# A change to a kernel

A Trainium2 kernel in Tile. Each change is traced through the code before it is run; then its result is given, and at the end why.

## The inputs

From the reference program:

~~~python
kernel_name = 'mk_decoder_postln_d2_seqx_r4_07ccd0'
~~~

The reference program's inputs, by name, type and shape:

~~~text
x: float32 [16, 128, 256]
ctx_1024: float32 [16, 128, 256]
mask_Bx1x1xS2_if1: int32 [16, 1, 1, 128]
L0_attn_c_attn_w: float32 [768, 256]
L0_attn_c_attn_b: float32 [768]
L0_attn_q2l_w: float32 [32, 16]
L0_attn_q2l_b: float32 [32]
L0_attn_kv2l_w: float32 [32, 16]
L0_attn_kv2l_b: float32 [32]
L0_attn_l2o_w: float32 [16, 32]
L0_attn_l2o_b: float32 [16]
L0_attn_wqk_w: float32 [32, 32]
L0_attn_wqk_b: float32 [32]
L0_attn_cproj_w: float32 [256, 256]
L0_attn_cproj_b: float32 [256]
L0_xattn_Wq: float32 [256, 256]
L0_xattn_bq: float32 [256]
L0_xattn_Wk: float32 [256, 256]
L0_xattn_bk: float32 [256]
L0_xattn_Wv: float32 [256, 256]
L0_xattn_bv: float32 [256]
L0_xattn_ln_gamma: float32 [256]
L0_xattn_ln_beta: float32 [256]
L0_ffn_w_gate: float32 [704, 256]
L0_ffn_w_up: float32 [704, 256]
L0_ffn_w_down: float32 [256, 704]
L1_attn_w_attn: float32 [512, 256]
L1_attn_b_attn: float32 [512]
L1_attn_w_k2: float32 [256, 256]
L1_attn_b_k2: float32 [256]
L1_attn_w_proj: float32 [256, 256]
L1_attn_b_proj: float32 [256]
L1_xattn_Wq: float32 [256, 256]
L1_xattn_bq: float32 [256]
L1_xattn_Wk: float32 [256, 256]
L1_xattn_bk: float32 [256]
L1_xattn_Wv: float32 [256, 256]
L1_xattn_bv: float32 [256]
L1_xattn_Wo: float32 [256, 256]
L1_xattn_bo: float32 [256]
L1_xattn_W1: float32 [256, 1024]
L1_xattn_b1: float32 [1024]
L1_xattn_W2: float32 [1024, 256]
L1_xattn_b2: float32 [256]
L1_xattn_g1: float32 [256]
L1_xattn_be1: float32 [256]
L1_xattn_g2: float32 [256]
L1_xattn_be2: float32 [256]
L1_ffn_weight: float32 [256, 256]
L1_ffn_bias: float32 [256]
~~~

## The kernel

This version passes the check below. Parts that the changes do not touch are left out, as marked.

~~~python
from contextlib import ExitStack
import concourse.bass as bass
import concourse.tile as tile
from concourse import mybir
from concourse.masks import make_causal_mask, make_identity
from concourse._compat import with_exitstack
F32 = mybir.dt.float32
BF16 = mybir.dt.bfloat16
I32 = mybir.dt.int32
U32 = mybir.dt.uint32
AF = mybir.ActivationFunctionType
ALU = mybir.AluOpType
AX = mybir.AxisListType
B, T, D, H, HD, LAT = 16, 128, 256, 16, 16, 32
P = 128
NS = 4
W3 = 3 * 4
VW = HD + 1
FF = 704
# ... lines 20 to 33 stand in the diff
        out[name] = slice(at, at + n)
        at += n
    return out, at
COL, NCOL = _places(COLS)
# ... lines 38 to 44 stand in the diff
    ("w_x0q", (P, 2, D)), ("w_x0kv", (P, 2, 2 * D)),
    ("w_gate", (P, NFC, D)), ("w_up", (P, NFC, D)), ("w_down", (P, 2, FF)),
    ("w_a1qk", (P, 2, 2 * 512)), ("w_a1k2", (P, 2, 512)), ("w_a1p", (P, 2, D)),
    ("w_x1q", (P, 2, 512)), ("w_x1k", (P, 2, 512)), ("w_x1v", (P, 2, H * VW)), ("w_x1o", (P, 2, D)),
    ("w_1", (P, 2, HID)), ("w_2", (P, 8, D)),
    ("w_f1", (P, 2, D)),
]
class Clock:
# ... lines 53 to 65 left out
    def run(self, eng, out, ins, cost, after=0.0):
        at = self.free[eng]
        k = self.key(out)
        for by, when in (self.wrote.get(k, (eng, 0.0)), self.read.get(k, (eng, 0.0))):
            at = max(at, when + 0.06 if by != eng else 0.0)
        for i in ins:
            by, when = self.wrote.get(self.key(i), (eng, 0.0))
            at = max(at, when + 0.06 if by != eng or eng == "GP" else 0.0)
# ... lines 74 to 79 left out
    def load(self, out, size, small=False):
        self.free["Q"] += size * P / (0.2e6 if not small else 0.1e6)
        self.wrote[self.key(out)] = ("Q", self.free["Q"])
# ... lines 83 to 89 left out
class Timed:
# ... lines 91 to 94 left out
    def fill(self, out, ins):
        bank = self._c.fresh.pop(Clock.key(out), None)
        if bank is None or self.filler is None:
            return
        lhsT, rhs = self.filler
        cost = 512 / 2400.0 * 1.04
        for _ in range(int(0.7 * self._c.wait(out, ins) / cost)):
            self._c.run("PE", bank, (), cost, 0.17)
            self._e.matmul(bank, lhsT=lhsT, rhs=rhs, start=True, stop=True)
    def _cost(self, op, out, ins, silu=False):
        n = max([_cols(out)] + [_cols(i) for i in ins])
        if self._n == "PE":
            lhsT, rhs = ins
            full = lhsT.dtype == F32
            cols = _cols(rhs)
# ... lines 110 to 151 left out
def decoder_kernel(ctx: ExitStack, tc: tile.TileContext, a: dict, out: bass.AP):
    nc = tc.nc
    clock = Clock()
    V, S, PE, GP = (
        Timed(clock, n, e) for n, e in (("V", nc.vector), ("S", nc.scalar), ("PE", nc.tensor), ("GP", nc.gpsimd))
    )
    const = ctx.enter_context(tc.tile_pool(name="const", bufs=1))
    own = ctx.enter_context(tc.tile_pool(name="own", bufs=1))
    wk = ctx.enter_context(tc.tile_pool(name="wk", bufs=2))
# ... lines 161 to 164 left out
    def load(name, queue, shape=None, src=None):
        w[name] = const.tile(list(shape or a[name].shape), F32, tag=name, name=name)
        queue.dma_start(out=w[name], in_=a[name] if src is None else src)
        clock.load(w[name], 4 * _cols(w[name]))
    def load_heads(name, at=0, n=H, queue=nc.sync):
        if name not in w:
            w[name] = const.tile([P, 2, a[name].shape[2] // 2], F32, tag=name, name=name)
        src = a[name][:, :, 32 * at : 32 * (at + n)].rearrange("p k (h d) -> p k h d", d=32)
        for kc in range(2):
            queue.dma_start(
                out=w[name][:, kc, HD * at : HD * (at + n)].rearrange("p (h d) -> p h d", d=HD),
                in_=src[:, kc, :, :HD],
            )
            clock.load(w[name], 4 * HD * n, True)
    incoming = {}
# ... lines 180 to 196 stand in the diff
    for name in ("w_q2l", "w_q2l_p"):
        load(name, nc.scalar)
    for name in ("cosT", "sinT"):
        load(name, nc.sync)
    raw_v = raw(wk, "e", (P, 2, D), a["w_qkv"][:, :, 2 * D :], nc.scalar, bufs=8)
    raw_l2o = raw(own, "D0", (P, 4 * VW), a["w_l2o"], nc.sync)
    for name in ("w_kv2l", "w_kv2l_p", "w_wqk"):
        load(name, nc.sync)
    rows = const.tile([P, NROW], F32, tag="rows", name="rows")
    nc.gpsimd.dma_start(out=rows, in_=a["rows"].partition_broadcast(P))
    clock.load(rows, 4 * NROW)
    load_input(1)
# ... lines 209 to 219 stand in the diff
    load("w_cproj", nc.sync)
    for name in ("w_x0kv", "w_x0q", "blk"):
        load(name, nc.sync)
    cols = w["cols"]
    def col(name, i=0):
        s = COL[name].start + i
        return cols[:, s : s + 1]
    def row(name):
        return rows[:, ROW[name]]
    ident = const.tile([P, P], F32, tag="ident", name="ident")
# ... lines 230 to 234 left out
    GP.memset(cm, 0.0)
    nc.gpsimd.affine_select(
        out=cm, in_=cm, compare_op=ALU.is_ge, fill=-1e30, base=0, pattern=[[-1, P]], channel_multiplier=1
    )
    GP.tensor_copy(causal, cm)
    strict = const.tile([P, P], F32, tag="strict", name="strict")
    GP.memset(strict, 1.0)
    nc.gpsimd.affine_select(
        out=strict, in_=strict, compare_op=ALU.is_gt, fill=0.0, base=0, pattern=[[1, P]], channel_multiplier=-1
# ... lines 244 to 270 stand in the diff
            parity[:, o : o + 1], ident.rearrange("p (g o d) -> p o g d", o=2, d=HD)[:, o], AX.XY, ALU.add
        )
    GP.tensor_scalar(parity_half, parity, 0.5, None, ALU.mult)
    ones3 = const.tile([P, P], BF16, tag="ones3", name="ones3")
    GP.memset(ones3, 1.0)
# ... lines 276 to 287 stand in the diff
        return turns[name] % n
    rings = {}
    def ring(pool, tag, bufs, shape, dtype, name):
        t = pool.tile(shape, dtype, tag=tag, name=name, bufs=bufs)
        held = rings.setdefault(tag, [])
        if len(held) >= bufs:
            old = min(held, key=clock.done)
            held.remove(old)
            clock.read[Clock.key(t)] = ("", clock.done(old))
        held.append(t)
        return t
    def psum(pool, tag, shape, name, dtype=F32):
        t = ring(pool, tag, 4, [P, 512], F32, "ps_" + name)
        clock.fresh[Clock.key(t)] = t[:, :]
# ... lines 302 to 307 left out
        if len(shape) == 2:
            v = v.rearrange("p (a b) -> p a b", b=shape[1])
        elif len(shape) == 3:
            v = v.rearrange("p (a b c) -> p a b c", b=shape[1], c=shape[2])
        return v
    def bank(shape, name, dtype=F32):
        return psum(ps_p, "p", shape, name, dtype)
    def work(tag, bufs, shape, name, dtype=F32):
        return ring(wk, tag, bufs, shape, dtype, name)
    def mine(s, tag, shape, name, dtype=F32):
# ... lines 318 to 323 stand in the diff
        mv = small(2, "bnmv", f"mv_{name}")
        V.bn_aggr(mv, st)
        ve = small(1, "ve", f"ve_{name}")
        GP.tensor_scalar(ve, mv[:, 1:2], EPS, None, ALU.add)
        r = small(1, "rstd", f"rstd_{name}")
        GP.tensor_tensor(r, ve, half, ALU.pow)
        return mv[:, 0:1], r
    def layernorm(dst, h, name):
# ... lines 332 to 335 left out
        S.activation(dst, h, AF.Identity, bias=mr, scale=r)
# ... lines 337 to 341 left out
    xs = {}
    def new_x(b, s, name):
        k = turn(f"x{s}", 2)
        return mine(s, f"x{k}_", [P, D], f"x_{name}_{b}")
    def transposed(src, n_chunks, dst, name):
        for c0 in range(0, n_chunks, 4):
            n = min(4, n_chunks - c0)
            t = bank((n, P), f"tr_{name}_{c0}")
# ... lines 350 to 372 stand in the diff
        def begin(ss, transposed_):
            for r in range(4):
                if masked is None:
                    PE.matmul(
                        ss[r], lhsT=ident_b, rhs=causal.unsqueeze(1).to_broadcast([P, 4, P]), start=True, stop=False
                    )
# ... lines 379 to 395 left out
        left = [small(16, "left", f"left{i}_{name}").rearrange("p (r c) -> p r c", c=4) for i in range(2)]
# ... lines 397 to 420 left out
        for r in range(4):
            e.append(work("e", 8, [P, 4, P], f"e_{name}_{r}"))
            S.activation(e[r], st[r], AF.Exp)
            if masked is None:
                GP.affine_select(
                    out=e[r], in_=e[r], compare_op=ALU.is_ge, fill=0.0, base=0, pattern=[[0, 4], [1, P]],
                    channel_multiplier=-1,
# ... lines 428 to 442 left out
        for c in range(4):
            PE.transpose(t[:, c * P : (c + 1) * P], ys[:, c, :], ident)
        no = 2 if pairs else 1
        t = t.rearrange("p (o n d) -> p o n d", o=no, d=32)
        ri = small(16, "ri", f"ri_{name}").rearrange("p (o n d) -> p o n d", o=no, d=1)
        V.reciprocal(ri, t[:, :, :, HD : HD + 1])
        y = mine(s, "y", [P, D], f"y_{name}")
        V.tensor_tensor(
            y.rearrange("p (n o d) -> p o n d", o=no, d=HD), t[:, :, :, :HD],
# ... lines 452 to 458 stand in the diff
    def features(y, s, name):
        yield "PE", "p", y
# ... lines 461 to 471 stand in the diff
    def to_grid(dst, src, n, size, top, least, magic, low, name):
        width = n * size
        s3 = src.rearrange("p (n s) -> p n s", s=size)
        am, sc, rc = (small(n, k, f"{k}_{name}", 2) for k in ("am", "sc", "rc"))
        V.tensor_reduce(am, s3, AX.X, ALU.max, apply_absolute_value=True)
        V.tensor_scalar(sc, am, 1.0 / top, least, ALU.mult, ALU.max)
        V.reciprocal(rc, sc)
# ... lines 479 to 487 left out
        if low is None:
            ab = work("ft", 1, [P, width], f"ft_{name}")
            S.activation(ab, xn, AF.Abs)
            V.scalar_tensor_tensor(xn, ab, -(2.0**-23), xn, ALU.mult, ALU.add)
        V.tensor_tensor(xn, xn, st, ALU.add)
        V.tensor_tensor(xn, xn, st, ALU.subtract)
        V.tensor_tensor(
            dst.rearrange("p (n s) -> p n s", s=size), x3, sc.unsqueeze(2).to_broadcast([P, n, size]), ALU.mult
        )
    def fp4(dst, src, width, name):
        to_grid(dst, src, width // 16, 16, 6.0, 1e-12, 1.5 * 2.0**22, 1.0 - 2.0**-23, name)
# ... lines 499 to 505 stand in the diff
        for kc in range(2):
            for oc in range(2):
                PE.transpose(t[:, 2 * kc + oc, :], raw_v[:, kc, oc * P : (oc + 1) * P], ident)
        vT = work("e", 8, [P, 4, P], "fold_vT")
        S.copy(vT, t)
        yield "PE", "p"
        t = bank((P,), "fold_k")
        PE.transpose(t, w["w_kv2l"], ident)
# ... lines 514 to 517 left out
        PE.matmul(p, lhsT=kT, rhs=raw_l2o, start=True, stop=True)
# ... lines 519 to 523 left out
        for kc in range(2):
            p = bank((H * VW,), f"fold_w{kc}")
            for oc in range(2):
                PE.matmul(
                    p[:, oc * 8 * VW : (oc + 1) * 8 * VW], lhsT=vT[:, 2 * kc + oc, :], rhs=m, start=True, stop=True
                )
            S.copy(wv[:, kc, :], p)
# ... lines 531 to 537 stand in the diff
                at = (2 * oc + i) * 4 * VW
                PE.matmul(
# ... lines 540 to 574 stand in the diff
        k = mine(s, "C", [P, 4, P], f"k0_{b}")
        rot = mine(s, "D", [P, 4, P], f"rot_{b}")
        for what, at, dst in (("q2l", 0, rot), ("kv2l", 2, k)):
            yield "PE", "p2", qk
            ps = [bank((4, P), f"lat{i}_{what}_{b}") for i in range(2)]
            for i in range(2):
# ... lines 581 to 588 left out
            for half_ in range(2):
                for i, (bias, tab) in enumerate(((what, cos), (what + "_p", sin))):
                    V.scalar_tensor_tensor(
                        ro[i][:, half_::2, :], ps[half_][:, i::2, :], col(bias), tab, ALU.add, ALU.mult
                    )
            GP.tensor_tensor(dst, ro[0], ro[1], ALU.add)
        yield "PE", "p", rot
        p = bank((4, P), f"qfk_{b}")
        PE.matmul(p, lhsT=w["w_wqk"], rhs=rot, start=True, stop=True)
# ... lines 598 to 613 stand in the diff
        t = mine(s, "ctx", [P, 2, P], f"ctx_{name}_{b}")
        nc.sync.dma_start(out=t, in_=a["ctxT"][:, :, b * T : (b + 1) * T])
        clock.wrote[clock.key(t)] = ("Q", max(clock.free["PE"], clock.free["Q"]) + 2.5)
        return t
# ... lines 618 to 627 stand in the diff
        for c in range(2):
            PE.matmul(
                p2[:, c, :], lhsT=kv[:, c * P : (c + 1) * P], rhs=kv[:, D + c * P : D + (c + 1) * P],
                start=True, stop=True,
            )
# ... lines 633 to 642 stand in the diff
            PE.matmul(p3[:, c, :], lhsT=qT[:, c, :], rhs=bd[:, c, :], start=True, stop=True)
# ... lines 644 to 650 stand in the diff
    gu = const.tile([P, 2, 2, FF], F32, tag="gu", name="gu")
    down = const.tile([P, NFC, D], F32, tag="down", name="qw_down")
    wf = const.tile([P, 2, D], F32, tag="qw_f1", name="qw_f1")
    def quantised_weights():
        yield ("V",)
        downs = []
        for which, name in enumerate(("w_gate", "w_up")):
            for t, i, j in raws[name]:
# ... lines 659 to 661 left out
                p = bank((4, P), f"wt_{name}_{j}")
                for jj in range(2):
                    for kc in range(2):
                        PE.transpose(p[:, 2 * kc + jj, :], q[:, jj * D + kc * P : jj * D + (kc + 1) * P], ident)
                n = min(2 * P, FF - j * P)
                for kc in range(2):
                    S.copy(
                        gu[:, which, kc, j * P : j * P + n],
# ... lines 670 to 690 stand in the diff
        for j in range(2):
            q = work("t2", 3, [P, D], f"raw_f1_{j}")
            nc.sync.dma_start(out=q, in_=a["w_f1"][:, j, :])
            yield ("V",)
            fp6(q, q, D, f"wf1_{j}")
            yield "PE", "p"
            transposed(q, 2, wf[:, :, j * P : (j + 1) * P], f"wf1_{j}")
    def l0_ffn(b, s):
# ... lines 699 to 701 left out
        qT = yield from features(q, s, f"xq_{b}")
        h = mine(s, "A", [P, FF], f"hh_{b}")
        w2 = FF // 2
        for j in range(2):
            cs = slice(j * w2, (j + 1) * w2)
            yield "PE", "p2", qT
            pg, pu = (bank((w2,), f"{n}_{b}_{j}") for n in ("pg", "pu"))
            for which, p in enumerate((pg, pu)):
                for kc in range(2):
                    PE.matmul(p, lhsT=qT[:, kc, :], rhs=gu[:, which, kc, cs], start=(kc == 0), stop=(kc == 1))
            si = work("silu", 1, [P, w2], f"silu_{b}_{j}")
            S.activation(si, pg, AF.Silu)
            V.tensor_tensor(h[:, cs], si, pu, ALU.mult)
# ... lines 715 to 741 stand in the diff
        qa = mine(s, "A", [P, 2, P], f"a1qa_{b}")
# ... lines 743 to 758 stand in the diff
                ALU.mult, ALU.add,
            )
        v = values(s, f"a1_{b}")
# ... lines 762 to 768 stand in the diff
        V.tensor_tensor(
            er[: P - 1, :, 0:4:3, :], ahead[: P - 1, :].rearrange("p (n o d) -> p n o d", o=2, d=HD),
            y[: P - 1, :].rearrange("p (n o d) -> p n o d", o=2, d=HD), ALU.subtract,
        )
        ss = quad(f"ma_{b}")
        rs = [slice(32 * r, 32 * r + 32) for r in range(4)]
# ... lines 775 to 778 left out
        for r in range(4):
# ... lines 780 to 782 left out
            else:
                S.copy(m[r], ss[r])
                GP.affine_select(
                    out=m[r], in_=m[r], compare_op=ALU.is_gt, fill=0.0, base=0, pattern=[[0, 4], [1, P]],
                    channel_multiplier=-1,
# ... lines 788 to 790 left out
        for i in range(2):
# ... lines 792 to 794 left out
                        p[32 * j : 32 * j + 32, i, :],
                        lhsT=er[: P - 1, 4 * i + j, 2 * o : 2 * o + 2, :].rearrange("p o d -> p (o d)"),
                        rhs=m[j][: P - 1, 2 * o + i, :], start=(o == 0), stop=False,
                    )
            PE.matmul(p[:, i, :], lhsT=y[:, i * P : (i + 1) * P], rhs=ident, start=False, stop=True)
        release("e", m)
# ... lines 801 to 807 stand in the diff
        mi = work("mi", 2, [P, P], f"mi_{b}", I32)
        nc.sync.dma_start(out=mi, in_=a["mask"][:, b * T : (b + 1) * T].partition_broadcast(P))
        q = mine(s, "B", [P, 2, P], f"x1q_{b}")
        k = mine(s, "C", [P, 4, P], f"x1k_{b}")
        yield "PE", "p", ctx_
        mb = work("mb", 2, [P, P], f"mb_{b}")
        V.tensor_scalar(mb, mi, 0.0, None, ALU.not_equal)
# ... lines 815 to 840 stand in the diff
        for i in range(2):
# ... lines 842 to 856 stand in the diff
        yield from layernorm_affine(z, h, "g2", xb, f"x1j_{b}")
        xs[b] = new_x(b, s, "x1")
# ... lines 859 to 869 stand in the diff
    def stages(b, s):
        ctx_ = context(b, s, "")
        yield from l0_attn(b, s)
        yield from l0_xattn(b, s, ctx_)
        yield from l0_ffn(b, s)
        yield from l1_attn(b, s)
        yield from l1_xattn(b, s, ctx_)
        yield from l1_ffn(b, s)
# ... lines 878 to 881 left out
    def release(name, tiles):
        if name == "place":
            name = f"place{NS - 1}"
        at = max(clock.done(t) for t in tiles)
        free[name].extend([at] * (B if name in ("gu", "wv") else 1))
    class Run:
        def __init__(self, age, gen, need):
            self.age, self.gen, self.need, self.ready = age, gen, need, 0.0
        def start(self):
            at = clock.free[self.need[0]]
            tiles = [clock.wrote.get(clock.key(n), ("", 0.0))[1] + 0.06 for n in self.need[1:] if not isinstance(n, str)]
            at = max([at] + (tiles or [self.ready]))
            for n in self.need[1:]:
                if not isinstance(n, str):
                    continue
                if n == "quad" or n[0] == "p" and n in ("p", "p2"):
                    held = sorted(clock.done(t) for t in rings.get("s" if n == "quad" else "p", []))
                    k = 4 if n == "quad" else int(n[1:] or 1)
                    if len(held) == 4:
                        at = max(at, held[k - 1])
                elif not free[n]:
                    return None
                else:
                    at = max(at, min(free[n]))
            return at
        def step(self):
            for n in self.need[1:]:
                if isinstance(n, str) and n in free:
                    free[n].remove(min(free[n]))
            clock.last = 0.0
            self.need = next(self.gen, None)
            self.ready = clock.last
# ... lines 914 to 920 stand in the diff
        for name in ("w_x1q", "w_x1k"):
            load_heads(name)
        for name in ("w_x1v", "w_x1o", "w_1", "w_2"):
            load(name, nc.sync)
        runs = [Run(-1, fold_values(), ("PE",)), Run(0.5, quantised_weights(), ("V",))]
        runs += [Run(b, stages(b, b % NS), ("PE", f"place{b % NS}")) for b in range(B)]
        while runs:
            able = [(r.start(), r.age, r) for r in runs]
            able = [r for r in able if r[0] is not None]
            first = min(r[0] for r in able)
# ... lines 931 to 934 left out
def _arrays(i):
# ... lines 936 to 939 left out
    def heads32(m):
        o = np.zeros((H, 32) + m.shape[1:], f)
        o[:, :HD] = m.reshape((H, HD) + m.shape[1:])
        return o.reshape((512,) + m.shape[1:])
# ... lines 944 to 949 left out
    def ones17(m, one):
        o = np.full(m.shape[:-1] + (H, VW), one, f)
        o[..., :HD] = m.reshape(m.shape[:-1] + (H, HD))
        return o.reshape(m.shape[:-1] + (H * VW,))
    swap = np.arange(LAT) ^ 1
    L0 = {k[8:]: v for k, v in i.items() if k.startswith("L0_attn_")}
    X0 = {k[9:]: v for k, v in i.items() if k.startswith("L0_xattn_")}
    A1 = {k[8:]: v for k, v in i.items() if k.startswith("L1_attn_")}
    X1 = {k[9:]: v for k, v in i.items() if k.startswith("L1_xattn_")}
    inv = (f(1.0) / f(10000.0) ** (np.arange(0, LAT, 2, dtype=f) / f(LAT))).astype(f)
    ang = np.repeat(np.outer(np.arange(T, dtype=f), inv).astype(f), 2, axis=-1)
    sign = np.where(np.arange(LAT) % 2 == 0, f(-1), f(1))
# ... lines 962 to 987 stand in the diff
        return split(o)
    l2o = np.zeros((LAT, VW), f)
    l2o[:, :HD] = L0["l2o_w"].T
    wa = A1["w_attn"]
    out = {
        "xT": split(i["x"].reshape(-1, D).T), "x": i["x"], "ctxT": split(i["ctx_1024"].reshape(-1, D).T),
# ... lines 994 to 1000 stand in the diff
        "w_wqk": diag(L0["wqk_w"].T, 4), "w_l2o": diag(l2o, 4), "w_cproj": split(L0["cproj_w"].T),
        "w_x0q": split(X0["Wq"].T), "w_x0kv": split(np.concatenate([X0["Wk"], X0["Wv"]], 0).T),
        "w_gate": pad(i["L0_ffn_w_gate"]), "w_up": pad(i["L0_ffn_w_up"]), "w_down": split(i["L0_ffn_w_down"]),
        "w_a1qk": split(np.concatenate([heads32(wa[:D]), heads32(wa[D:])], 0).T),
        "w_a1k2": split(heads32(A1["w_k2"]).T), "w_a1p": split(A1["w_proj"].T),
        "w_x1q": split(heads32(X1["Wq"].T).T), "w_x1k": split(heads32(X1["Wk"].T).T),
        "w_x1v": split(ones17(X1["Wv"], 0.0)), "w_x1o": split(X1["Wo"]),
        "w_1": split(X1["W1"]), "w_2": split(X1["W2"]),
# ... lines 1009 to 1020 left out
    for name, shape in ARRAYS:
# ... lines 1022 to 1030 left out
~~~

## The check

Each version is built for the chip and then run in the instruction-level simulator with its race detector on. The run must end, and the outputs must be finite and agree with the reference within bounds. A version can fail by a data race, a semaphore race, a deadlock, NaN or inf, wrong values, a read of memory that it has not written, or a refusal by the build. The simulator fills memory that was never written with NaN and refuses most reads of bytes that still belong to an earlier tile. Tile gives a tile its slot at its first write; tiles of one tag take their slots in the order in which the code first writes them, while other ready work may be reordered; a deadlock over slots is found when the kernel is built.

## Change 1, to the kernel above

~~~diff
--- before.py
+++ after.py
@@ -20,14 +20,16 @@
 NFC = 6
 HID = 1024
 EPS = 1e-5
-COLS = [
-    ("qkv", 6), ("q2l", 1), ("q2l_p", 1), ("kv2l", 1), ("kv2l_p", 1), ("wqk", 1),
-    ("x0q", 2), ("a1q", 4), ("a1k", 4), ("a1k2", 4), ("x1q", 4), ("x1k", 4), ("b1", 8), ("sel", 1),
+COLS = [("v", 2), ("q2l", 1), ("q2l_p", 1), ("kv2l", 1), ("kv2l_p", 1), ("wqk", 1)]
+ROWS = [("l2o", H * VW), ("x0g", D), ("x0b", D), ("g1", D), ("be1", D), ("g2", D), ("be2", D)]
+BIASES = [
+    ("qkv", 0, 0, 512), ("x0kv", 1, P, 512), ("x1v", 0, P, H * VW), ("cproj", 2, P, D), ("a1p", 2, P + D, D),
+    ("x1o", 3, P, D), ("x1b2", 3, P + D, D), ("f1", 0, P + H * VW, D),
+    ("x0q", 0, 656, 256), ("a1k2", 2, 656, 256), ("a1qk", 0, 784, 512), ("x1q", 0, 912, 256), ("x1k", 2, 912, 256),
+    ("b1_0", 0, 1040, 512), ("b1_1", 0, 1168, 512),
 ]
-ROWS = [
-    ("l2o", H * VW), ("cproj", D), ("x0kv", 2 * D), ("x0g", D), ("x0b", D), ("a1p", D),
-    ("x1v", H * VW), ("x1o", D), ("x1b2", D), ("g1", D), ("be1", D), ("g2", D), ("be2", D), ("f1", D),
-]
+SPREAD = ("qkv", "x0q", "a1k2", "a1qk", "x1q", "x1k", "b1_0", "b1_1")
+NB = 1296
 def _places(parts):
     at, out = 0, {}
     for name, n in parts:
@@ -38,7 +40,7 @@
 ROW, NROW = _places(ROWS)
 ARRAYS = [
     ("xT", (P, 2, B * T)), ("x", (B, T, D)), ("ctxT", (P, 2, B * T)), ("mask", (1, B * T)),
-    ("cols", (P, NCOL)), ("rows", (1, NROW)),
+    ("cols", (P, NCOL)), ("rows", (1, NROW)), ("biases", (4, NB)),
     ("cosT", (P, T)), ("sinT", (P, T)), ("blk", (P, P)),
     ("w_qkv", (P, 2, 3 * D)), ("w_q2l", (P, P)), ("w_q2l_p", (P, P)), ("w_kv2l", (P, P)), ("w_kv2l_p", (P, P)),
     ("w_wqk", (P, P)), ("w_l2o", (P, 4 * VW)), ("w_cproj", (P, 2, D)),
@@ -180,17 +182,26 @@
     def load_input(b):
         t = wk.tile([P, 2, P], F32, tag="xin", name=f"xT_in_{b}", bufs=3)
         nc.sync.dma_start(out=t, in_=a["xT"][:, :, b * T : (b + 1) * T])
-        u = wk.tile([P, D], F32, tag="x0", name=f"x_in_{b}", bufs=3)
-        nc.sync.dma_start(out=u, in_=a["x"][b])
         if b < NS:
             clock.load(t, 8 * P)
-            clock.load(u, 4 * D)
-        incoming[b] = (t, u)
+        incoming[b] = t
     def raw(pool, tag, shape, src, queue, **kw):
         t = pool.tile(list(shape), F32, tag=tag, name=f"raw_{tag}", **kw)
         queue.dma_start(out=t, in_=src)
         clock.load(t, 4 * _cols(t))
         return t
+    braw = []
+    for i, queue in ((1, nc.scalar), (2, nc.gpsimd)):
+        n = (656, NB - 656)[i - 1]
+        t = own.tile([P, n], F32, tag=f"A{i}", name=f"braw{i}")
+        GP.memset(t, 0.0)
+        for g in range(4):
+            queue.dma_start(
+                out=t[32 * g : 32 * g + 3, :],
+                in_=a["biases"][g : g + 1, 656 * (i - 1) : 656 * (i - 1) + n].partition_broadcast(3),
+            )
+        clock.load(t, 4 * n * 12 // P, True)
+        braw.append(t)
     load("w_qkv", nc.sync, (P, 2, 2 * D), a["w_qkv"][:, :, : 2 * D])
     load("cols", nc.scalar)
     load_input(0)
@@ -209,11 +220,12 @@
     load_input(2)
     raws = {"w_gate": [], "w_up": []}
     for name, at, tag, n in (
-        ("w_gate", 0, "A", 4), ("w_gate", 4, "B", 2), ("w_up", 0, "C", 2), ("w_up", 2, "D", 2), ("w_up", 4, "y", 2)
+        ("w_gate", 0, "e", 2), ("w_gate", 2, "A", 2), ("w_gate", 4, "B", 2),
+        ("w_up", 0, "C", 2), ("w_up", 2, "D", 2), ("w_up", 4, "t2", 2),
     ):
         src = a[name][:, at : at + n, :]
-        if tag == "y":
-            t = raw(wk, "t2", (P, n, D), src, nc.sync, bufs=3)
+        if tag in ("e", "t2"):
+            t = raw(wk, tag, (P, n, D), src, nc.sync, bufs=8 if tag == "e" else 3)
         else:
             t = raw(own, f"{tag}{NS - 1}", (P, n, D), src, nc.sync)
         raws[name] += [(t, i, at + i) for i in range(0, n, 2)]
@@ -244,27 +256,22 @@
     )
     half = const.tile([P, 1], F32, tag="half", name="half")
     GP.memset(half, -0.5)
+    unit = const.tile([P, 32], F32, tag="unit", name="unit")
+    V.tensor_reduce(unit, ident.rearrange("p (r i) -> p i r", i=32), AX.X, ALU.add)
     pick = const.tile([P, 4], BF16, tag="pick", name="pick")
-    GP.memset(pick, 0.0)
-    for r in range(4):
-        for i in range(3):
-            nc.gpsimd.affine_select(
-                out=pick, in_=pick, compare_op=ALU.not_equal, fill=1.0, base=-32 * r - 4 * i, pattern=[[-1, 4]],
-                channel_multiplier=1,
-            )
+    pick_f = const.tile([P, 4], F32, tag="pick_f", name="pick_f")
+    V.tensor_reduce(pick_f, unit[:, :W3].rearrange("p (i c) -> p c i", c=4), AX.X, ALU.add)
+    V.tensor_copy(pick, pick_f)
+    group = const.tile([P, 4], F32, tag="group", name="group")
+    V.tensor_reduce(group, ident.rearrange("p (g i) -> p g i", i=32)[:, :, :3], AX.X, ALU.add)
+    sel = const.tile([P, 4, P], BF16, tag="sel", name="sel")
+    V.tensor_copy(sel, group.unsqueeze(2).to_broadcast([P, 4, P]))
     maxima = [const.tile([P, 4, 32], BF16, tag=f"maxima{i}", name=f"maxima{i}") for i in range(2)]
     for t in maxima:
         GP.memset(t, 0.0)
     errors = [const.tile([P, 8, 4, HD], F32, tag=f"errors{i}", name=f"errors{i}") for i in range(2)]
     for t in errors:
         GP.memset(t, 0.0)
-    dense = [const.tile([P, P], F32, tag=f"dense{o}", name=f"dense{o}") for o in range(2)]
-    for o, t in enumerate(dense):
-        GP.memset(t, 0.0)
-        GP.tensor_copy(
-            t[:, 64 * o : 64 * o + 64].rearrange("p (r d) -> p r d", d=HD),
-            ident.rearrange("p (r d) -> p r d", d=32)[:, :, :HD],
-        )
     parity, parity_half = (const.tile([P, 2], F32, tag=n, name=n) for n in ("parity", "parity_half"))
     for o in range(2):
         V.tensor_reduce(
@@ -276,12 +283,8 @@
     PE.filler = (ident_b, ones3.unsqueeze(1).to_broadcast([P, 4, P]))
     terms = const.tile([P, 1], F32, tag="terms", name="terms")
     GP.memset(terms, 0.0)
-    for r in range(4):
-        for i, term in enumerate((-998244352.0, -1753088.0, -2560.0)):
-            nc.gpsimd.affine_select(
-                out=terms, in_=terms, compare_op=ALU.not_equal, fill=term, base=-32 * r - i, pattern=[[0, 1]],
-                channel_multiplier=1,
-            )
+    for i, term in enumerate((-998244352.0, -1753088.0, -2560.0)):
+        V.scalar_tensor_tensor(terms, unit[:, i : i + 1], term, terms, ALU.mult, ALU.add)
     turns = {}
     def turn(name, n):
         turns[name] = turns.get(name, -1) + 1
@@ -318,6 +321,32 @@
         return ring(own, f"{tag}{s}", 1, shape, dtype, name)
     def small(n, tag, name, bufs=4):
         return ring(sm, tag, bufs, [P, n], F32, name)
+    later = const.tile([P, 2], F32, tag="later", name="later")
+    V.tensor_scalar(later[:, 0:1], unit[:, 0:1], 1.0, None, ALU.subtract)
+    V.tensor_tensor(later[:, 1:2], later[:, 0:1], unit[:, 1:2], ALU.add)
+    def three_terms(dst, src, n):
+        left = src
+        for i in range(2):
+            t = work("silu", 1, [P, n], "term", BF16)
+            S.copy(t, left)
+            to = dst if i == 1 else work("fC", 1, [P, n], "left")
+            V.scalar_tensor_tensor(to, t, later[:, i : i + 1], left, ALU.mult, ALU.add)
+            left = to
+    bt = const.tile([P, NB], BF16, tag="bt", name="bt")
+    three_terms(bt[:, :656], braw[0], 656)
+    three_terms(bt[:, 656:], braw[1], NB - 656)
+    place = {name: (g, c, n) for name, g, c, n in BIASES}
+    g, c, n = place["a1p"]
+    GP.tensor_scalar(bt[32 * g : 32 * g + 32, c : c + n], bt[32 * g : 32 * g + 32, c : c + n], 2.0, None, ALU.mult)
+    bl = const.tile([P, H * VW], BF16, tag="bl", name="bl")
+    def bias_row(p, name, waits=()):
+        PE.fill(p, waits)
+        if name == "l2o":
+            g, src = 0, bl
+        else:
+            g, c, n = place[name]
+            src = bt[:, c : c + n]
+        PE.matmul(p, lhsT=sel[:, g, :], rhs=src, start=True, stop=False)
     def moments(h, name):
         st = small(6, "bnst", f"st_{name}")
         V.bn_stats(st, h)
@@ -350,23 +379,30 @@
             for i in range(n):
                 PE.transpose(t[:, i, :], src[:, (c0 + i) * P : (c0 + i + 1) * P], ident)
             S.copy(dst[:, c0 : c0 + n, :], t)
-    def project(p, stationary, rhs):
+    def project(p, weight, rhs, bias):
+        PE.fill(p, [rhs])
+        g, c, n = place[bias]
+        PE.matmul(p, lhsT=bt[:, c : c + P], rhs=sel[:, g : g + n // P, :], start=True, stop=False)
         for c in range(p.shape[1]):
             for kc in range(2):
-                PE.matmul(p[:, c, :], lhsT=stationary(c, kc), rhs=rhs[:, kc, :], start=(kc == 0), stop=(kc == 1))
+                PE.matmul(
+                    p[:, c, :], lhsT=weight[:, kc, c * P : (c + 1) * P], rhs=rhs[:, kc, :], start=False,
+                    stop=(kc == 1 and c == p.shape[1] - 1),
+                )
+    def product(p, lhsT, weight, name):
+        bias_row(p, name, [lhsT])
+        n = lhsT.shape[1]
+        for c in range(n):
+            PE.matmul(p, lhsT=lhsT[:, c, :], rhs=weight[:, c, :], start=False, stop=(c == n - 1))
     def by_groups(ss, lhsT, rhs, start, stop):
         for c in range(4):
             for r in range(4):
                 PE.matmul(ss[r][:, c, :], lhsT=lhsT(r, c), rhs=rhs(r, c), start=start, stop=stop and c == 3)
     def quad(name):
         return [psum(ps_s, "s", (4, P), f"{name}_{r}") for r in range(4)]
-    def by_parity(dst, p, bias):
+    def by_parity(dst, p):
         for o in range(2):
-            for j in range(2):
-                S.activation(
-                    dst[:, 2 * o + j, :], p[:, j, :], AF.Identity, bias=bias[:, 2 * o + j : 2 * o + j + 1],
-                    scale=parity[:, o : o + 1],
-                )
+            S.activation(dst[:, 2 * o : 2 * o + 2, :], p, AF.Identity, scale=parity[:, o : o + 1])
     def attention(b, s, q, k, v, masked, name):
         nq = q.shape[1]
         pairs = nq == 2
@@ -452,7 +488,7 @@
             ri.to_broadcast([P, no, 16 // no, HD]), ALU.mult,
         )
         return y
-    def with_bias(b, s, name, tag="z"):
+    def with_bias(b, s, name, tag):
         t = mine(s, tag, [P, D], f"xb_{name}_{b}")
         GP.tensor_tensor(t, xs[b], row(name), ALU.add)
         return t
@@ -461,11 +497,10 @@
         yT = mine(s, "yT", [P, 2, P], f"yT_{name}")
         transposed(y, 2, yT, name)
         return yT
-    def out_proj(yT, weight, residual, s, name):
+    def out_proj(yT, weight, bias, residual, s, name):
         yield "PE", "p", yT
         p = bank((D,), f"op_{name}")
-        for c in range(2):
-            PE.matmul(p, lhsT=yT[:, c, :], rhs=weight[:, c, :], start=(c == 0), stop=(c == 1))
+        product(p, yT, weight, bias)
         h = mine(s, "yT", [P, D], f"h_{name}")
         V.tensor_tensor(h, p, residual, ALU.add)
         return h
@@ -499,7 +534,6 @@
     def fp6(dst, src, width, name):
         to_grid(dst, src, width // 32, 32, 7.5, 1e-30, 1.5 * 2.0**20, None, name)
     wv = const.tile([P, 2, H * VW], F32, tag="wv", name="wv")
-    hb = {}
     def fold_values():
         yield "PE", "p"
         t = bank((4, P), "fold_t")
@@ -531,7 +565,7 @@
         p = bank((H * VW,), "fold_b")
         for oc in range(2):
             PE.matmul(
-                p[:, oc * 8 * VW : (oc + 1) * 8 * VW], lhsT=col("qkv", 4 + oc).to_broadcast([P, P]), rhs=m,
+                p[:, oc * 8 * VW : (oc + 1) * 8 * VW], lhsT=col("v", oc).to_broadcast([P, P]), rhs=m,
                 start=True, stop=False,
             )
             for i in range(2):
@@ -540,35 +574,21 @@
                     p[:, at : at + 4 * VW], lhsT=col("kv2l").to_broadcast([P, P]), rhs=raw_l2o, start=False, stop=(i == 1)
                 )
         V.tensor_tensor(row("l2o"), p, row("l2o"), ALU.add)
-        release("wv", [rows, wv])
-        yield "PE", "p"
-        p = bank((10,), "biases")
-        at = COL["a1q"].start
-        for o in range(2):
-            PE.matmul(p, lhsT=dense[o], rhs=cols[:, at + o : at + 20 : 2], start=(o == 0), stop=(o == 1))
-        bias = const.tile([P, 10], F32, tag="biases", name="biases")
-        S.copy(bias, p)
-        for name, i, f in (("a1q", 0, HD**-0.5), ("a1k2", 4, HD**-0.5 * 0.01), ("x1q", 6, HD**-0.5)):
-            hb[name] = const.tile([P, 2], F32, tag="b_" + name, name="b_" + name)
-            GP.tensor_scalar(hb[name], bias[:, i : i + 2], f, None, ALU.mult)
-        for name, i in (("a1k", 2), ("x1k", 8)):
-            hb[name] = const.tile([P, 4], F32, tag="b_" + name, name="b_" + name)
-            GP.tensor_tensor(
-                hb[name].rearrange("p (o j) -> p o j", o=2), bias[:, i : i + 2].unsqueeze(1).to_broadcast([P, 2, 2]),
-                parity.unsqueeze(2).to_broadcast([P, 2, 2]), ALU.mult,
-            )
+        three_terms(bl, row("l2o"), H * VW)
+        release("wv", [bl, wv])
     def values(s, name):
         v = mine(s, "v", [P, H * VW + HD], f"v_{name}")
         GP.memset(v[:, H * VW :], 0.0)
         return v
     def l0_attn(b, s):
-        xT, xs[b] = incoming[b]
+        xT = incoming[b]
+        xs[b] = new_x(b, s, "in")
+        nc.sync.dma_start(out=xs[b], in_=a["x"][b])
         yield "PE", "p", xT
         p = bank((4, P), f"qk_{b}")
-        project(p, lambda c, kc: w["w_qkv"][:, kc, c * P : (c + 1) * P], xT)
+        project(p, w["w_qkv"], xT, "qkv")
         qk = mine(s, "A", [P, 4, P], f"qk_{b}")
-        for c in range(4):
-            S.activation(qk[:, c, :], p[:, c, :], AF.Identity, bias=col("qkv", c))
+        S.copy(qk, p)
         cos = w["cosT"].unsqueeze(1).to_broadcast([P, 2, P])
         sin = w["sinT"].unsqueeze(1).to_broadcast([P, 2, P])
         q = mine(s, "B", [P, 4, P], f"q0_{b}")
@@ -598,16 +618,14 @@
         S.activation(q, p, AF.Identity, bias=wqk_b, scale=LAT**-0.5)
         yield "PE", "p", "wv", xT
         p = bank((H * VW,), f"v0_{b}")
-        for kc in range(2):
-            PE.matmul(p, lhsT=xT[:, kc, :], rhs=wv[:, kc, :], start=(kc == 0), stop=(kc == 1))
+        product(p, xT, wv, "l2o")
         v = values(s, f"a0_{b}")
-        V.tensor_tensor(v[:, : H * VW], p, row("l2o"), ALU.add)
-        xb = with_bias(b, s, "cproj")
+        S.copy(v[:, : H * VW], p)
         if b + 3 < B:
             load_input(b + 3)
         y = yield from attention(b, s, q, k, v, None, f"a0_{b}")
         yT = yield from features(y, s, f"a0_{b}")
-        h = yield from out_proj(yT, w["w_cproj"], xb, s, f"a0_{b}")
+        h = yield from out_proj(yT, w["w_cproj"], "cproj", xs[b], s, f"a0_{b}")
         xs[b] = new_x(b, s, "a0")
         yield from layernorm(xs[b], h, f"a0_{b}")
     def context(b, s, name):
@@ -618,10 +636,9 @@
     def l0_xattn(b, s, ctx_):
         yield "PE", "p", ctx_
         p = bank((2 * D,), f"x0kv_{b}")
-        for kc in range(2):
-            PE.matmul(p, lhsT=ctx_[:, kc, :], rhs=w["w_x0kv"][:, kc, :], start=(kc == 0), stop=(kc == 1))
+        product(p, ctx_, w["w_x0kv"], "x0kv")
         kv = mine(s, "A", [P, 2 * D], f"kv_{b}")
-        V.tensor_tensor(kv, p, row("x0kv"), ALU.add)
+        S.copy(kv, p)
         xT = yield from features(xs[b], s, f"x0_{b}")
         yield "PE", "p", kv, xT
         p2 = bank((2, P), f"x0m_{b}")
@@ -633,10 +650,9 @@
         bd = work("bd", 1, [P, 2, P], f"bd_{b}")
         V.tensor_tensor(bd, p2, w["blk"].unsqueeze(1).to_broadcast([P, 2, P]), ALU.mult)
         p = bank((2, P), f"x0q_{b}")
-        project(p, lambda c, kc: w["w_x0q"][:, kc, c * P : (c + 1) * P], xT)
-        qT = mine(s, "z", [P, 2, P], f"x0q_{b}")
-        for c in range(2):
-            S.activation(qT[:, c, :], p[:, c, :], AF.Identity, bias=col("x0q", c))
+        project(p, w["w_x0q"], xT, "x0q")
+        qT = mine(s, "B", [P, 2, P], f"x0q_{b}")
+        S.copy(qT, p)
         yield "PE", "p", bd, qT
         p3 = bank((2, P), f"x0a_{b}")
         for c in range(2):
@@ -644,7 +660,7 @@
         h = mine(s, "yT", [P, D], f"h_x0_{b}")
         V.tensor_tensor(h, p3.rearrange("p a b -> p (a b)"), xs[b], ALU.add)
         xb = with_bias(b, s, "x0b", "y")
-        z = mine(s, "z", [P, D], f"z_x0_{b}")
+        z = mine(s, "C", [P, D], f"z_x0_{b}")
         yield from layernorm_affine(z, h, "x0g", xb, f"x0i_{b}")
         xs[b] = new_x(b, s, "x0")
         yield from layernorm(xs[b], z, f"x0_{b}")
@@ -670,21 +686,22 @@
                         p[:, 2 * kc : 2 * kc + 2, :].rearrange("p j n -> p (j n)")[:, :n],
                     )
                 yield ("V",)
-            downs.append(mine(NS - 1, "AD"[which], [P, FF], f"raw_down_{which}"))
-            nc.sync.dma_start(out=downs[which], in_=a["w_down"][:, which, :])
-        for j, q in enumerate(downs):
-            fp4(q, q, FF, f"down_{j}")
-            for f0 in (0, 4):
-                yield "PE", "p"
-                t = bank((4, P), f"wt_down_{j}_{f0}")
-                for f in range(f0, min(f0 + 4, NFC)):
-                    n = min(P, FF - f * P)
-                    PE.transpose(t[:n, f - f0, :], q[:, f * P : f * P + n], ident)
-                if f0 == 0:
-                    S.copy(down[:, 0:4, j * P : (j + 1) * P], t)
-                else:
-                    S.copy(down[:, 4, j * P : (j + 1) * P], t[:, 0, :])
-                    S.copy(down[:64, 5, j * P : (j + 1) * P], t[:64, 1, :])
+            for at, n in ((0, 384), (384, 320)):
+                q = mine(NS - 1, "ABCD"[len(downs)], [P, n], f"raw_down_{which}_{at}")
+                nc.sync.dma_start(out=q, in_=a["w_down"][:, which, at : at + n])
+                downs.append((which, at // P, n, q))
+        for j, f0, n, q in downs:
+            fp4(q, q, n, f"down_{j}_{f0}")
+            yield "PE", "p"
+            t = bank((3, P), f"wt_down_{j}_{f0}")
+            for f in range(3):
+                m = min(P, n - f * P)
+                PE.transpose(t[:m, f, :], q[:, f * P : f * P + m], ident)
+            if f0 == 0:
+                S.copy(down[:, 0:3, j * P : (j + 1) * P], t)
+            else:
+                S.copy(down[:, 3:5, j * P : (j + 1) * P], t[:, 0:2, :])
+                S.copy(down[:64, 5, j * P : (j + 1) * P], t[:64, 2, :])
             yield ("V",)
         release("gu", [gu, down])
         release("place", [gu])
@@ -715,27 +732,25 @@
         yield "V", h
         fp4(h, h, FF, f"h_{b}")
         yield "PE", "p2", h
-        hT = mine(s, "D", [P, NFC, P], f"hT_{b}")
-        transposed(h, 4, hT, f"hq_{b}")
+        hT = [mine(s, "B", [P, 4, P], f"hT0_{b}"), mine(s, "C", [P, 2, P], f"hT1_{b}")]
+        transposed(h, 4, hT[0], f"hq_{b}")
         t = bank((2, P), f"tr_hq_{b}_5")
         for f in (4, 5):
             n = min(P, FF - f * P)
             PE.transpose(t[:n, f - 4, :], h[:, f * P : f * P + n], ident)
-        S.copy(hT[:, 4, :], t[:, 0, :])
-        S.copy(hT[:64, 5, :], t[:64, 1, :])
-        yield "PE", "p", hT
+        S.copy(hT[1][:, 0, :], t[:, 0, :])
+        S.copy(hT[1][:64, 1, :], t[:64, 1, :])
+        yield "PE", "p", *hT
         p = bank((D,), f"dn_{b}")
         for f in range(NFC):
             n = min(P, FF - f * P)
-            PE.matmul(p, lhsT=hT[:n, f, :], rhs=down[:n, f, :], start=(f == 0), stop=(f == NFC - 1))
+            PE.matmul(p, lhsT=hT[f // 4][:n, f % 4, :], rhs=down[:n, f, :], start=(f == 0), stop=(f == NFC - 1))
         r = mine(s, "yT", [P, D], f"h_f0_{b}")
         V.tensor_tensor(r, p, xs[b], ALU.add)
         xs[b] = new_x(b, s, "f0")
         yield from layernorm(xs[b], r, f"f0_{b}")
     def l1_attn(b, s):
         xT = yield from features(xs[b], s, f"x1a_{b}")
-        ahead = mine(s, "ahead", [P, D], f"ahead_{b}")
-        nc.sync.dma_start(out=ahead[: P - 1, :], in_=xs[b][1:P, :])
         sc = HD**-0.5
         q = mine(s, "B", [P, 2, P], f"a1q_{b}")
         k = mine(s, "C", [P, 4, P], f"a1k_{b}")
@@ -743,16 +758,14 @@
         ka = mine(s, "D", [P, 4, P], f"a1ka_{b}")
         yield "PE", "p", xT
         p = bank((4, P), f"a1qk_{b}")
-        project(p, lambda c, kc: w["w_a1qk"][:, kc, c * P : (c + 1) * P], xT)
-        for j in range(2):
-            S.activation(q[:, j, :], p[:, j, :], AF.Identity, bias=hb["a1q"][:, j : j + 1], scale=sc)
+        project(p, w["w_a1qk"], xT, "a1qk")
+        S.activation(q, p[:, 0:2, :], AF.Identity, scale=sc)
         V.scalar_tensor_tensor(qa, q, 0.02, q, ALU.mult, ALU.min)
-        by_parity(k, p[:, 2:4, :], hb["a1k"])
+        by_parity(k, p[:, 2:4, :])
         yield "PE", "p", xT
         p = bank((2, P), f"a1k2_{b}")
-        project(p, lambda c, kc: w["w_a1k2"][:, kc, c * P : (c + 1) * P], xT)
-        for j in range(2):
-            S.activation(ka[:, 2 + j, :], p[:, j, :], AF.Tanh, bias=hb["a1k2"][:, j : j + 1], scale=sc * 0.01)
+        project(p, w["w_a1k2"], xT, "a1k2")
+        S.activation(ka[:, 2:4, :], p, AF.Tanh, scale=sc * 0.01)
         for o in range(2):
             GP.tensor_scalar(
                 ka[:, 2 * o : 2 * o + 2, :], ka[:, 2:4, :], parity_half[:, o : o + 1], parity_half[:, o : o + 1],
@@ -762,7 +775,8 @@
         v3 = v[:, : H * VW].rearrange("p (h d) -> p h d", d=VW)
         GP.memset(v3[:, :, HD : HD + 1], 1.0)
         GP.tensor_copy(v3[:, :, :HD], xs[b].rearrange("p (h d) -> p h d", d=HD))
-        xb = with_bias(b, s, "a1p")
+        ahead = mine(s, "yT", [P, D], f"ahead_{b}")
+        nc.sync.dma_start(out=ahead[: P - 1, :], in_=xs[b][1:P, :])
         y = yield from attention(b, s, q, k, v, None, f"a1_{b}")
         yield "PE", "quad", "e", "err", ka, qa
         er = errors[turn("errors", 2)]
@@ -801,7 +815,7 @@
         release("err", [er])
         yT = mine(s, "yT", [P, 2, P], f"yT_a1_{b}")
         S.copy(yT, p)
-        h = yield from out_proj(yT, w["w_a1p"], xb, s, f"a1_{b}")
+        h = yield from out_proj(yT, w["w_a1p"], "a1p", xs[b], s, f"a1_{b}")
         xs[b] = new_x(b, s, "a1")
         yield from layernorm(xs[b], h, f"a1_{b}")
     def l1_xattn(b, s, ctx_):
@@ -815,26 +829,23 @@
         mr = mine(s, "mr", [P, P], f"mr_{b}", BF16)
         V.tensor_scalar(mr, mi, 0.0, terms, ALU.is_equal, ALU.mult)
         p = bank((2, P), f"x1k_{b}")
-        project(p, lambda c, kc: w["w_x1k"][:, kc, c * P : (c + 1) * P], ctx_)
-        by_parity(k, p, hb["x1k"])
+        project(p, w["w_x1k"], ctx_, "x1k")
+        by_parity(k, p)
         GP.tensor_tensor(k, k, mb.unsqueeze(1).to_broadcast([P, 4, P]), ALU.mult)
         yield "PE", "p", ctx_
         p = bank((H * VW,), f"x1v_{b}")
-        for kc in range(2):
-            PE.matmul(p, lhsT=ctx_[:, kc, :], rhs=w["w_x1v"][:, kc, :], start=(kc == 0), stop=(kc == 1))
+        product(p, ctx_, w["w_x1v"], "x1v")
         v = values(s, f"x1_{b}")
-        V.tensor_tensor(v[:, : H * VW], p, row("x1v"), ALU.add)
-        xb = with_bias(b, s, "x1o")
+        S.copy(v[:, : H * VW], p)
         xT = yield from features(xs[b], s, f"x1_{b}")
         yield "PE", "p", xT
         p = bank((2, P), f"x1q_{b}")
-        project(p, lambda c, kc: w["w_x1q"][:, kc, c * P : (c + 1) * P], xT)
-        for j in range(2):
-            S.activation(q[:, j, :], p[:, j, :], AF.Identity, bias=hb["x1q"][:, j : j + 1], scale=HD**-0.5)
+        project(p, w["w_x1q"], xT, "x1q")
+        S.activation(q, p, AF.Identity, scale=HD**-0.5)
         y = yield from attention(b, s, q, k, v, mr, f"x1_{b}")
         yT = yield from features(y, s, f"x1y_{b}")
-        h = yield from out_proj(yT, w["w_x1o"], xb, s, f"x1_{b}")
-        t = mine(s, "z", [P, D], f"x1_{b}")
+        h = yield from out_proj(yT, w["w_x1o"], "x1o", xs[b], s, f"x1_{b}")
+        t = mine(s, "C", [P, D], f"x1_{b}")
         yield from layernorm_affine(t, h, "g1", row("be1"), f"x1i_{b}")
         tT = yield from features(t, s, f"x1t_{b}")
         ff = []
@@ -842,15 +853,14 @@
             yield "PE", "p", tT
             ff.append(mine(s, "AD"[i], [P, 4, P], f"ff{i}_{b}"))
             p = bank((4, P), f"ff_{b}_{i}")
-            project(p, lambda c, kc: w["w_1"][:, kc, (4 * i + c) * P : (4 * i + c + 1) * P], tT)
-            for c in range(4):
-                S.activation(ff[i][:, c, :], p[:, c, :], AF.Relu, bias=col("b1", 4 * i + c))
-        GP.tensor_tensor(t, t, row("x1b2"), ALU.add)
+            project(p, w["w_1"][:, :, 4 * i * P : 4 * (i + 1) * P], tT, f"b1_{i}")
+            S.activation(ff[i], p, AF.Relu)
         xb = with_bias(b, s, "be2", "B")
         yield "PE", "p", *ff
         p = bank((D,), f"ff2_{b}")
+        bias_row(p, "x1b2", ff)
         for c in range(8):
-            PE.matmul(p, lhsT=ff[c // 4][:, c % 4, :], rhs=w["w_2"][:, c, :], start=(c == 0), stop=(c == 7))
+            PE.matmul(p, lhsT=ff[c // 4][:, c % 4, :], rhs=w["w_2"][:, c, :], start=False, stop=(c == 7))
         h = mine(s, "yT", [P, D], f"h_ff_{b}")
         V.tensor_tensor(h, p, t, ALU.add)
         z = mine(s, "y", [P, D], f"z_x1_{b}")
@@ -859,11 +869,10 @@
         yield from layernorm(xs[b], z, f"x1_{b}")
     def l1_ffn(b, s):
         yield "V", xs[b]
-        xb = with_bias(b, s, "f1")
         q = mine(s, "y", [P, D], f"f1q_{b}")
         fp6(q, xs[b], D, f"f1_{b}")
         qT = yield from features(q, s, f"f1_{b}")
-        h = yield from out_proj(qT, wf, xb, s, f"f1_{b}")
+        h = yield from out_proj(qT, wf, "f1", xs[b], s, f"f1_{b}")
         y = mine(s, "y", [P, D], f"out_{b}")
         yield from layernorm(y, h, f"f1_{b}")
         nc.sync.dma_start(out=out[b], in_=y)
@@ -914,7 +923,6 @@
     with tc.manual_schedule(engines={PE.engine, V.engine, S.engine, GP.engine, nc.sync.engine}):
         wqk_b = const.tile([P, 1], F32, tag="wqk_b", name="wqk_b")
         GP.tensor_scalar(wqk_b, col("wqk"), LAT**-0.5, None, ALU.mult)
-        GP.tensor_tensor(row("a1p"), row("a1p"), row("a1p"), ALU.add)
         for name, at in (("w_a1qk", 0), ("w_a1qk", H), ("w_a1k2", 0)):
             load_heads(name, at)
         load("w_a1p", nc.sync)
@@ -962,26 +970,28 @@
     cosT = np.tile(np.cos(ang).T, (4, 1)).astype(f)
     sinT = np.tile((np.sin(ang) * sign).T, (4, 1)).astype(f)
     blk = np.kron(np.eye(8, dtype=f), np.full((HD, HD), HD**-0.5, f))
-    sel = np.zeros((P, 1), f)
-    sel[HD::32] = 1.0
-    x1q = heads32(X1["bq"]).reshape(4, P).T.copy()
-    x1q[HD::32] = HD**0.5
     cols = {
-        "qkv": L0["c_attn_b"].reshape(6, P).T,
+        "v": L0["c_attn_b"][2 * D :].reshape(2, P).T,
         "q2l": np.tile(L0["q2l_b"], 4)[:, None], "q2l_p": np.tile(L0["q2l_b"][swap], 4)[:, None],
         "kv2l": np.tile(L0["kv2l_b"], 4)[:, None], "kv2l_p": np.tile(L0["kv2l_b"][swap], 4)[:, None],
         "wqk": np.tile(L0["wqk_b"], 4)[:, None],
-        "x0q": X0["bq"].reshape(2, P).T,
-        "a1q": heads32(A1["b_attn"][:D]).reshape(4, P).T, "a1k": heads32(A1["b_attn"][D:]).reshape(4, P).T,
-        "a1k2": heads32(A1["b_k2"]).reshape(4, P).T,
-        "x1q": x1q, "x1k": heads32(X1["bk"]).reshape(4, P).T, "b1": X1["b1"].reshape(8, P).T, "sel": sel,
     }
     rows = {
-        "l2o": ones17(np.tile(L0["l2o_b"], H), 1.0), "cproj": L0["cproj_b"],
-        "x0kv": np.concatenate([X0["bk"], X0["bv"]]), "x0g": X0["ln_gamma"], "x0b": X0["ln_beta"],
-        "a1p": A1["b_proj"], "x1v": ones17(X1["bv"], 1.0), "x1o": X1["bo"], "x1b2": X1["b2"],
-        "g1": X1["g1"], "be1": X1["be1"], "g2": X1["g2"], "be2": X1["be2"], "f1": i["L1_ffn_bias"],
+        "l2o": ones17(np.tile(L0["l2o_b"], H), 1.0), "x0g": X0["ln_gamma"], "x0b": X0["ln_beta"],
+        "g1": X1["g1"], "be1": X1["be1"], "g2": X1["g2"], "be2": X1["be2"],
     }
+    added = {
+        "qkv": L0["c_attn_b"][: 2 * D], "x0q": X0["bq"], "a1qk": A1["b_attn"], "a1k2": A1["b_k2"],
+        "x1q": X1["bq"], "x1k": X1["bk"], "b1_0": X1["b1"][:512], "b1_1": X1["b1"][512:],
+        "x0kv": np.concatenate([X0["bk"], X0["bv"]]), "x1v": ones17(X1["bv"], 1.0), "cproj": L0["cproj_b"],
+        "a1p": A1["b_proj"], "x1o": X1["bo"], "x1b2": X1["b2"], "f1": i["L1_ffn_bias"],
+    }
+    biases = np.zeros((4, NB), f)
+    for name, g, c, n in BIASES:
+        m = added[name]
+        m = m.reshape(-1, P) if name in SPREAD else m[None, :]
+        for k, r in enumerate(m):
+            biases[g + k, c : c + len(r)] = r
     def pad(m):
         o = np.zeros((NFC * P, m.shape[1]), f)
         o[:FF] = m
@@ -994,7 +1004,7 @@
         "mask": i["mask_Bx1x1xS2_if1"].reshape(1, -1),
         "cols": np.concatenate([cols[n] for n, _ in COLS], 1),
         "rows": np.concatenate([rows[n] for n, _ in ROWS])[None, :],
-        "cosT": cosT, "sinT": sinT, "blk": blk,
+        "biases": biases, "cosT": cosT, "sinT": sinT, "blk": blk,
         "w_qkv": split(L0["c_attn_w"].T),
         "w_q2l": diag(L0["q2l_w"].T, 4, 2), "w_q2l_p": diag(L0["q2l_w"][swap].T, 4, 2),
         "w_kv2l": diag(L0["kv2l_w"].T, 4, 2), "w_kv2l_p": diag(L0["kv2l_w"][swap].T, 4, 2),
~~~

### Trace

**Step 1. The hunks in order.**
- `COLS`, `ROWS`, `BIASES`, `SPREAD`, `NB`: most biases move to a new `biases` array (4, 1296).
- `load_input`: the `x0` tile is dropped. `braw` goes to own slots `A1` and `A2`.
- `raws`: gate chunks 0-1 go to wk tag `e`, and the rest to A3, B3, C3, D3 and `t2`.
- Constants: `unit`, `pick`, `group`, `sel` and `terms` are built by reductions, and `dense` is removed.
- `three_terms`, `bt`, `bl`, `bias_row`, `project` and `product` put the bias in PSUM by a bf16 matmul.
- `by_parity`, `out_proj`, `fold_values`: their bias handling changes.
- Stages: tags `z` and `ahead` go away in favour of B, C and yT; `xs[b]` is loaded into `new_x`.
- `quantised_weights`: w_down is done in four pieces. `hT` is split in two.
- Host arrays follow.

**Step 2. Do any `BIASES` rectangles overlap?** Columns 0..128 hold qkv in groups 0-3. Group 0 then has x1v at 128..400 and f1 at 400..656. Group 1 has x0kv at 128..640. Group 2 has cproj at 128..384 and a1p at 384..640. Group 3 has x1o and x1b2 in the same two ranges. At 656..784, x0q is in groups 0-1 and a1k2 in 2-3. a1qk fills 784..912; x1q and x1k share 912..1040; b1_0 and b1_1 end at 1296 = NB. Nothing overlaps, and the cut at 656 splits no entry.

**Step 3. Is `braw` fully written before it is read?** `GP.memset(t, 0.0)` covers all 128 partitions. Four DMAs then write partitions 32g..32g+2, with source `a["biases"][g : g + 1, ...].partition_broadcast(3)`, the form already used for `mask` with a column slice. Sizes are 656 and 640 floats, inside the 704-float `A` tile. The next A1 tile comes from batch 1, and it waits for the ScalarE and VectorE reads in `three_terms`. Tile tracks the memset-to-DMA overlap.

**Step 4. The selector constants.** `unit[p,i]` sums `ident[p, 32r+i]` over r, so it is 1 where p%32 = i. `pick_f[p,c]` sums `unit[:, 4i+c]` for i = 0..2, which is 1 for p%32 in {c, 4+c, 8+c}; the old code filled p = 32r+4i+c. `terms` adds each constant on p%32 = i, the same positions as before. `group[p,g]` is 1 for p in 32g..32g+2, and `sel[p,g,:]` repeats it in bf16, where 0 and 1 are exact. All reductions write F32 and run along the free dimension, as the Trainium skill requires of VectorE.

**Step 5. Does `three_terms` split correctly?** `later[:,0]` is 0 at p%32 = 0 and -1 elsewhere. `later[:,1]` is 0 at 0 and 1, and -1 elsewhere.
- Trip 0: t = bf16(src), `left` = src on residue 0 and src-t0 elsewhere.
- Trip 1: t1 = bf16(left); residue 0 and 1 keep `left`, and the others lose t1.

The write to bf16 `dst` gives t0, t1 and the second remainder on residues 0, 1, 2. Residues 3..31 are zero in `bt`, and finite in `bl` where `sel` is zero. Slots: the second `silu` tile waits on the VectorE read of the first, which depends on nothing later. `fC` is taken once per call. The largest term is 656×2 = 1312 bytes against 352×4 = 1408 for `silu`. No cycle arises from these one-slot tags.

**Step 6. Does the bias matmul land where it should?** In `project`, out[i,k,j] = Σp bt[p,c+i]·sel[p,g+k,j], which is the three-term sum for row g+k. For qkv, four chunks fill 512 columns, one bank. For a1k2, g = 2 and `sel[:, 2:4, :]` gives two chunks. The host writes `biases[g + k, c : c + len(r)]`, which agrees. In `bias_row`, out[i,j] = Σ sel[p,g,i]·src[p,j], constant over rows. x1v gives 272 columns.

**Step 7. Accumulation flags.** The Trainium skill's PSUM page says a first matmul clears the written bits of its whole bank on the 32-partition quadrants it writes, and later ones add where set. Here one `start=True` matmul covers every column of p, and all later ones have `start=False`. Could `PE.fill` intervene? It pops `fresh` before the bias matmul, so any filler precedes the clear, and a later call finds nothing. `stop` falls on the last chunk only, as in `stop=stop and c == 3` of `by_groups`; the page also says that flag has no observable effect on hardware.

**Step 8. Scale and bias algebra.** Old q was sc·p + sc·b; now it is sc·(p+b). `by_parity` scales p+b by the parity column, and the old bias was also multiplied by `parity`. The tanh factor sc·0.01 matches the removed HD**-0.5·0.01. The a1p doubling moves to `bt[64:96, 384:640]`, exact in bf16. The value ones column comes from `ones17(X1["bv"], 1.0)` and from `row("l2o")`, which is split into `bl` after the fold adds to it. `release("wv", [bl, wv])` follows that write.

**Step 9. The x slots.** New per-batch order is in, a0, x0, f0, a1, x1, hence slots 0,1,0,1,0,1. x0 overwrites "in", whose last read is `V.tensor_tensor(h, p, residual, ALU.add)` before it. Batch b+4 takes slot 0 from a1, whose readers were emitted before the place was freed. The sync DMA waits only on earlier emissions, so no cycle closes.

**Step 10. Reused tags.** x0q in B and z in C follow attention, which consumed q and k. `hT` takes B and C after z was normalised. `ahead` in yT comes after both projections read xT; its reader `er` precedes `yT_a1`, and it reads only rows `: P - 1`, which the DMA wrote. t in C is held until the ff2 add, while ff uses A and D, xb uses B, h uses yT and z uses y. No tile is claimed while a later-emitted reader still needs it.

**Step 11. w_down.** After the gate loop (e, A3, B3 read) A and B are claimed; after the up loop (C3, D3, t2) C and D. Widths 384 and 320 are multiples of 16. For f0 = 3, m = 128, 128, 64, written to `down[:, 3:5]` and `down[:64, 5]`. The ffn reads `hT[f // 4][:n, f % 4, :]`, so f = 5 reads 64 written rows.

**Step 12. Could the gate raw in `e` deadlock the eight slots?** raw_v, this raw and vT take three slots. The `quantised_weights` run begins on `("V",)` at the first free VectorE time, and this raw is first in its list, so its readers should come early. The initial tokens of `free["e"]` are in omitted lines, so this is the least closed point.

**Step 13. Space and leftover names.** `rows` shrinks from 3872 to 1808 floats, and `dense`, z, `ahead` and `x0` go. Additions are about 2592+544+1024 bytes plus at most 2624 for `fC`, a net decrease. No printed line still names `hb`, `dense`, `col("sel")` or the removed rows; the omitted lines cannot be checked.

**Step 14. Forecast.** No fault was followed to a failure. The riskiest new access is the shared-bank bias accumulation, closed by `start=True` spanning all of p with `start=False` afterwards. The residual doubt is the `e` slot order. A pass is expected.

Verdict before the run: it passes the check (chance of passing: 80 in 100).

### Result

The version passed the check.

## Why change 1 passed

A near version deadlocked:

~~~text
DeadlockException: Deadlock detected!
Tile x_in_8_4038 (needed by I-4039, InstDMACopy from kernel.py::186) is waiting for a slot of tag 'x0' of pool 'wk' (bufs=3); all of that tag's slots are held by x_in_5_699, x_in_6_1520, x_in_7_3806.
If the tiles on a line above must be live at the same time, raise bufs= for their tag or give some of them another tag.
  line 1044, in kernel: with _tile.TileContext(nc) as tc:
~~~

From that version to this one (the hunks that bear on the fault; 11 others are left out):

~~~diff
--- before.py
+++ after.py
@@ -183,10 +183,7 @@
         t = wk.tile([P, 2, P], F32, tag="xin", name=f"xT_in_{b}", bufs=3)
         nc.sync.dma_start(out=t, in_=a["xT"][:, :, b * T : (b + 1) * T])
-        u = wk.tile([P, D], F32, tag="x0", name=f"x_in_{b}", bufs=3)
-        nc.sync.dma_start(out=u, in_=a["x"][b])
         if b < NS:
             clock.load(t, 8 * P)
-            clock.load(u, 4 * D)
-        incoming[b] = (t, u)
+        incoming[b] = t
     def raw(pool, tag, shape, src, queue, **kw):
         t = pool.tile(list(shape), F32, tag=tag, name=f"raw_{tag}", **kw)
@@ -591,8 +582,10 @@
         return v
     def l0_attn(b, s):
-        xT, xs[b] = incoming[b]
+        xT = incoming[b]
+        xs[b] = new_x(b, s, "in")
+        nc.sync.dma_start(out=xs[b], in_=a["x"][b])
         yield "PE", "p", xT
         p = bank((4, P), f"qk_{b}")
-        project(p, w["w_qkv"], xT, ("qkv", 0))
+        project(p, w["w_qkv"], xT, "qkv")
         qk = mine(s, "A", [P, 4, P], f"qk_{b}")
         S.copy(qk, p)
~~~

The easiest place to break was the life of the input residual. `out_proj(yT, w["w_cproj"], "cproj", xs[b], s, ...)` now reads `xs[b]` itself, after `load_input(b + 3)` and the whole of `attention`. In the kernel before the change, `xb = with_bias(b, s, "cproj")` stood before that load and was the input tile's last read.

The near version still took `u` from tag `x0` with `bufs=3`. Batch 5 therefore emits the DMA for `x_in_8` before its own last read of `x_in_5`. The message shows that DMA waiting while `x_in_5`, `x_in_6` and `x_in_7` hold every slot. It does not name the rest of the cycle. Likely the sync DMA, held in order by `tc.manual_schedule`, blocks later loads that instructions ahead of the release need.

Here `load_input` fetches only `xT`, whose last read, `product(p, xT, wv, "l2o")`, precedes the next load. The residual goes to `xs[b] = new_x(b, s, "in")`. Six `new_x` tiles per batch over two slots put each batch's `in` on slot 0, after the previous `a1` of that place, whose readers are emitted earlier. So that wait looks only backwards. The rule comes from the message and the check: a tile needs a free slot at its first write.

On a chip. No chip run of this version is shown, and a pass in the simulator leaves that open.

The trace in hindsight. The forecast was right. Step 9 decided it: it counts slots 0,1,0,1,0,1 and closes with "waits only on earlier emissions", which is the property the near version lacked. Step 14 nevertheless ranked the bias accumulation as riskiest; the near run points to the residual's slot instead. The trace also did not say that the removed `with_bias` had ended the input tile's life before `load_input(b + 3)`.

Recounted and agreeing: 3872 and 1808 floats in `rows`, 2592, 544 and 1024 bytes added, 1296 bias columns. Step 12 rested on the omitted initial tokens of `free["e"]`; the pass settles that doubt for the build and the simulator. Step 13's leftover names in omitted lines are settled likewise.

To carry over. When a change removes an early copy and reads the source tile directly later, check whether a prefetch into that tile's tag is emitted between the old last read and the new one, and whether a slot remains for it.
